# Two mixture-of-experts feed-forward passes around causal ALiBi multi-query attention

A Trainium2 kernel in raw Bass, and a series of changes to it. Each change is traced through the code, then its result is given.

The kernel takes 1024 tokens through a routed FFN, causal attention with 32 heads over one shared key and value, and the routed FFN again. Each engine runs its own instruction stream, and counting semaphores are the ordering between streams. Attention goes batch by batch: PE computes masked scores, DVE takes row maxima, and the scores are computed again transposed with the maxima subtracted, so that ACT's `Exp` writes `pr`, PE's `weigh` multiplies it by the values and DVE's `normalise` divides by the weight sums. Queries, keys and maxima are split into three bf16 parts, stored to DRAM and loaded back as rows of `qside` and `kT`. The FFN and attention buffers are overlapping views of one `arena`, and PSUM banks are shared between phases by number.

## The inputs

The reference program's inputs, by name, type and shape:

~~~text
L0_attn_hidden_states: float32 [4, 256, 512]
L0_attn_Wqkv: float32 [512, 544]
L0_attn_Wo: float32 [512, 512]
L0_ffn_router_w: float32 [512, 16]
L0_ffn_router_b: float32 [16]
L0_ffn_router_bias: float32 [16]
L0_ffn_ew1: float32 [16, 512, 128]
L0_ffn_eb1: float32 [16, 128]
L0_ffn_ew2: float32 [16, 512, 128]
L0_ffn_eb2: float32 [16, 128]
L0_ffn_ew3: float32 [16, 128, 512]
L0_ffn_eb3: float32 [16, 512]
L0_ffn_sw1: float32 [512, 256]
L0_ffn_sb1: float32 [256]
L0_ffn_sw2: float32 [512, 256]
L0_ffn_sb2: float32 [256]
L0_ffn_sw3: float32 [256, 512]
L0_ffn_sb3: float32 [512]
~~~

## The kernel

This version passes the check below. Parts that the changes do not touch are left out, as marked.

~~~python
from contextlib import ExitStack
import numpy as np
import concourse.bass as bass
from concourse import mybir
from concourse.alu_op_type import AluOpType as ALU
F32 = mybir.dt.float32
BF16 = mybir.dt.bfloat16
I32 = mybir.dt.int32
U32 = mybir.dt.uint32
ACT = mybir.ActivationFunctionType
AX_X = mybir.AxisListType.X
ds = bass.ds
P = 128
BATCH, SEQ, DIM = 4, 256, 512
TOKENS = BATCH * SEQ
NT = TOKENS // P
KC = DIM // P
E, GROUPS, INTER = 16, 4, 128
SHARED = 256
CHOICES = 2
JOBS = CHOICES * TOKENS // P + E - 1
JP = 32
HEADS, HD = 32, 16
QT = SEQ // P
NEG = -1e30
EPS = 1e-5
QPART = (0, 0, 0, 1, 1, 2)
KPART = (0, 1, 2, 0, 1, 0)
R_ALIBI = len(QPART) * HD
R_MAX = R_ALIBI + 6
ROWS = R_MAX + 3
C_ID, C_IOTA, C_PIDX, C_TILE, C_END = 0, 128, 256, 257, 273
B_UP, B_ONE, B_ID, B_MASK, B_END = 0, 128, 256, 384, 640
def bf16_parts(a):
    parts, rest = [], a.astype(np.float64)
    for _ in range(3):
        bits = rest.astype(np.float32).view(np.uint32)
        bits = (bits + 0x7FFF + ((bits >> 16) & 1)) & np.uint32(0xFFFF0000)
        part = bits.astype(np.uint32).view(np.float32)
        parts.append(part)
        rest = rest - part
    return np.stack(parts)
def shape_constants():
    i = np.arange(P)
    const_f = np.zeros((P, C_END), np.float32)
    const_f[:, C_ID:C_ID + P] = np.eye(P)
    const_f[:, C_IOTA:C_IOTA + P] = i[None, :]
    const_f[:, C_PIDX] = i
    const_f[:, C_TILE:C_TILE + CHOICES * NT] = np.tile(np.arange(NT) * P, CHOICES)[None, :]
    const_b = np.zeros((P, B_END), np.float32)
    const_b[:, B_UP:B_UP + P] = i[:, None] < i[None, :]
    const_b[:, B_ONE:B_ONE + P] = 1.0
    const_b[:, B_ID:B_ID + P] = np.eye(P)
    later = np.where(i[None, :] <= i[:, None], 0.0, NEG)
    const_b[:, B_MASK:B_MASK + 2 * P] = np.concatenate([later, later.T], 1)
    slopes = (2.0 ** (-2.0 ** (-(np.log2(HEADS) - 3)))) ** np.arange(1, HEADS + 1, dtype=np.float64)
    slopes = slopes.astype(np.float32).astype(np.float64)
    pos = np.arange(SEQ, dtype=np.float64)
    rows_q = np.concatenate([
        np.broadcast_to(bf16_parts(slopes)[:, :, None], (3, HEADS, SEQ)),
        bf16_parts(-slopes[:, None] * pos[None, :])]).astype(np.float32)
    rows_k = np.concatenate([np.tile(pos, (3, 1)), np.ones((6, SEQ))]).astype(np.float32)
    return {"const_f": const_f, "const_b": const_b, "rows_q": np.ascontiguousarray(rows_q), "rows_k": rows_k}
def build(nc, x_in, wqkv_in, wo_in, rw_in, rb_in, rbias_in, ew1, eb1, ew2, eb2, ew3, eb3,
          sw1, sb1, sw2, sb2, sw3, sb3, const_f, const_b, rows_q, rows_k, out):
    with ExitStack() as ctx:
        def sb(name, shape, dt=F32):
            return ctx.enter_context(nc.sbuf_tensor(name, shape, dt))
        sems = {}
        def sem(name):
            if name not in sems:
                sems[name] = ctx.enter_context(nc.semaphore(name))
            return sems[name]
        xn_dram = nc.dram_tensor("xn_dram", (TOKENS, DIM), F32).ap()
        y_dram = nc.dram_tensor("y_dram", (JOBS * P, DIM), F32).ap()
        b12_dram = nc.dram_tensor("b12_dram", (3, E + 2, 2 * INTER), BF16).ap()
        q_dram = nc.dram_tensor("q_dram", (2, 3, DIM, SEQ), BF16).ap()
        k_dram = nc.dram_tensor("k_dram", (2, 3, HD, SEQ), BF16).ap()
        m_dram = nc.dram_tensor("m_dram", (2, 3, QT * HEADS, P), BF16).ap()
# ... lines 80 to 83 left out
        sw3s = sb("sw3s", [P, SHARED // P, DIM])
        wqkv = sb("wqkv", [P, KC, DIM + 2 * HD])
        wo = sb("wo", [P, KC, DIM])
        rw = sb("rw", [P, KC, E])
        cf = sb("cf", [P, C_END])
        cb = sb("cb", [P, B_END], BF16)
        b12x = sb("b12x", [3, (E + 2) * 2 * INTER], BF16)
        eb3x = sb("eb3x", [E + 1, DIM])
        rbc = sb("rbc", [P, 2, E])
        neghalf = sb("neghalf", [P, NT])
        st = sb("st", [P, NT, 6])
        mv = sb("mv", [P, NT, 2])
        varE = sb("varE", [P, NT])
        rstd = sb("rstd", [P, NT])
        ident = cf[:, C_ID:C_ID + P]
        iota = cf[:, C_IOTA:C_IOTA + P]
        upper = cb[:, B_UP:B_UP + P]
        ones = cb[:, B_ONE:B_ONE + P]
        identb = cb[:, B_ID:B_ID + P]
        mask = cb[:, None, B_MASK:B_MASK + P].to_broadcast([P, 2, P])
        mask_t = cb[:, None, B_MASK + P:B_MASK + 2 * P].to_broadcast([P, 2, P])
        WORDS = 13570
        arena = sb("arena", [P, WORDS])
        used = {"ffn": 0, "att": 0}
        def view(kind, shape, dt=F32, at=None):
            n = int(np.prod(shape[1:]))
            words = n if dt != BF16 else (n + 1) // 2
            if at is None:
                at = used[kind]
                used[kind] += words
                assert used[kind] <= WORDS, (kind, used[kind])
            v = arena[0:shape[0], at:at + words]
            if dt != F32:
                v = v.bitcast(dt)
            if len(shape) == 2:
                return v
            names = "abcd"[:len(shape) - 1]
            return v.rearrange(f"p ({' '.join(names)}) -> p {' '.join(names)}",
                               **{c: s for c, s in zip(names, shape[1:])})
        xn = view("ffn", [P, 2, DIM])
        used["att"] = used["ffn"]
        xnT = view("ffn", [P, NT, KC, P])
        xg = view("ffn", [P, 2, DIM])
# ... lines 127 to 158 left out
        sjf = view("ffn", [P, 2, CHOICES * NT])
        listf = view("ffn", [P, JP])
        listu = view("ffn", [P, JP], U32)
        jexf = view("ffn", [1, JP])
        jex = view("ffn", [1, JP], I32)
        jcmp = view("ffn", [1, JP, E], at=yg_at + CHOICES * NT * P // 2 + CHOICES * NT * JP)
        qside = view("att", [P, 2, HEADS, SEQ], BF16)
        kT = view("att", [P, 2, SEQ], BF16)
        xaT_at = used["att"]
        xaT = view("att", [P, KC, SEQ])
        pr_at = used["att"]
        pr = view("att", [P, 2, 3 * 2 * P])
        qp = view("att", [P, 3, KC, SEQ], BF16, at=pr_at)
        qr = view("att", [P, SEQ])
        kp = view("att", [HD, 3, SEQ], BF16)
        kr = qr[0:HD, :]
        vv = view("att", [P, 2, QT, HD + 1])
        rec = view("att", [P, 2, QT, 2])
        m3 = view("att", [P, HEADS, 3])
        nm = view("att", [P, QT, HEADS])
        mr = view("att", [QT * HEADS, P])
        mp = view("att", [QT * HEADS, 3, P], BF16)
        attn = xn
        aT = view("att", [P, KC, P], at=xaT_at)
        ps = ctx.enter_context(nc.psum_tensor("ps", [P, 8, 512], F32))
        PS_GU, PS_HT, PS_Y, PS_XT, PS_MISC = 0, 2, 3, 5, 7
        ps_logit = ps[:, PS_MISC, 0:NT * E].rearrange("p (t e) -> p t e", e=E)
        ps_rank = ps[:, PS_MISC, 128:256].rearrange("p (t e) -> p t e", e=E)
        ps_count = ps[:, PS_MISC, 256:256 + E]
        ps_list = ps[:, PS_MISC, 288:288 + 2 * JP]
        PS_ST, PS_S, PS_O, PS_A = 0, 4, 6, 7
        def bc(ap, shape):
            return ap.to_broadcast(shape)
        b12f = hT[0:E + 2, 0, :]
        b12p = ysb[0:E + 2, 0, 0:3 * INTER].bitcast(BF16).rearrange("p (k f) -> p k f", k=3)
        block = ctx.enter_context(nc.Block())
        def ffn_sp(f):
            for t in range(NT):
                sp_ = nc.sync
                sp_.wait_ge(sem(f"xn{f}"), t + 1)
                sp_.dma_start(xn_dram[t * P:(t + 1) * P, :], xn[:, t % 2, :]).then_inc(sem(f"xn_out{f}_{t % 2}"), 16)
            def store(j, par):
                nc.sync.wait_ge(sem(f"y_sb{f}"), j + 1)
                nc.sync.dma_start(y_dram[ds(j * P, P), :], ysb[:, par, :]).then_inc(sem(f"y_out{f}_{par}"), 16)
            with nc.sync.Fori(0, JOBS // 2) as i:
                store(2 * i, 0)
                store(2 * i + 1, 1)
            store(JOBS - 1, 0)
        def att_sp():
            def q_rows(b):
                p = b % 2
                nc.sync.wait_ge(sem("q_parts"), 3 * KC * (b + 1))
                for k in range(3):
                    nc.sync.dma_start(q_dram[p, k].rearrange("(c p) t -> p c t", p=P), qp[:, k]).then_inc(sem(f"q_out{p}"), 16)
                nc.sync.wait_ge(sem("k_parts"), 3 * (b + 1))
                nc.sync.dma_start(k_dram[p].rearrange("k d t -> d k t"), kp[:]).then_inc(sem(f"q_out{p}"), 16)
                nc.sync.wait_ge(sem(f"q_out{p}"), 64 * (b // 2 + 1))
                if b >= 2:
                    nc.sync.wait_ge(sem("st_done"), HEADS // 2 * (b - 1))
                for r in range(6):
                    nc.sync.dma_start(qside[r * HD:(r + 1) * HD, p],
                                      q_dram[p, QPART[r]].rearrange("(h d) t -> d h t", d=HD)).then_inc(sem(f"q_in{p}"), 16)
                    nc.sync.dma_start(kT[r * HD:(r + 1) * HD, p], k_dram[p, KPART[r]]).then_inc(sem(f"q_in{p}"), 16)
            def m_rows(b):
                p = b % 2
                nc.sync.wait_ge(sem("m_parts"), 3 * (b + 1))
                nc.sync.dma_start(m_dram[p].rearrange("k r q -> r k q"), mp[:]).then_inc(sem(f"m_out{p}"), 16)
                nc.sync.wait_ge(sem(f"m_out{p}"), 16 * (b // 2 + 1))
                for q in range(QT):
                    nc.sync.dma_start(qside[R_MAX:ROWS, p, :, q * P:(q + 1) * P],
                                      m_dram[p, :, q * HEADS:(q + 1) * HEADS, :]).then_inc(sem(f"m_in{p}"), 16)
            q_rows(0)
            q_rows(1)
            m_rows(0)
            for b in range(BATCH):
                if b + 1 < BATCH:
                    m_rows(b + 1)
                if b + 2 < BATCH:
                    q_rows(b + 2)
        @block.sync
# ... lines 239 to 282 left out
        def att_pool():
            pool = nc.gpsimd
            pool.wait_ge(sem("final0"), NT)
            for p in range(2):
                pool.dma_start(qside[R_ALIBI:R_MAX, p], rows_q).then_inc(sem("rows_in"), 16)
                pool.dma_start(kT[R_ALIBI:ROWS, p], rows_k).then_inc(sem("rows_in"), 16)
            for b in range(BATCH):
                pool.wait_ge(sem("a_var"), b + 1)
                pool.tensor_tensor(rstd[:, 2 * b:2 * b + 2], varE[:, 2 * b:2 * b + 2], neghalf[:, 0:2], ALU.pow).then_inc(sem("a_rstd"), 1)
        @block.gpsimd
        def _(pool):
            pool.dma_start(cb[:], const_b).then_inc(sem("cb_in"), 16)
            pool.memset(neghalf[:], -0.5).then_inc(sem("neghalf"), 1)
            pool.wait_ge(sem("neghalf"), 1)
            ffn_pool(0)
            att_pool()
            ffn_pool(1)
        def ffn_act(f):
# ... lines 301 to 318 left out
            def gather_copy(j, par):
                act.wait_ge(sem(f"xgt{f}"), j + 1)
                act.copy(xgT[:, par].rearrange("p c q -> p (c q)"), ps[:, PS_XT + par, :]).then_inc(sem(f"xgT{f}"), 1)
            def silu(j, par):
                act.wait_ge(sem(f"gu{f}"), j + 1)
                act.activation(sg[:, par, 0:INTER], ps[:, PS_GU + par, 0:INTER], ACT.Silu).then_inc(sem(f"silu{f}"), 1)
            def h_copy(j, par):
                act.wait_ge(sem(f"ht{f}"), j + 1)
                act.copy(hT[:, par, 0:INTER], ps[:, PS_HT, P * par:P * par + P]).then_inc(sem(f"hT{f}"), 1)
            def body(j, par, last=False):
                h_copy(j - 1, 1 - par)
                silu(j, par)
                if not last:
                    gather_copy(j + 1, 1 - par)
            gather_copy(0, 0)
            silu(0, 0)
            gather_copy(1, 1)
            with act.Fori(0, JOBS // 2 - 1) as i:
                body(2 * i + 1, 1)
                body(2 * i + 2, 0)
            body(JOBS - 2, 1)
            body(JOBS - 1, 0, last=True)
            h_copy(JOBS - 1, 0)
        def att_act():
            act = nc.scalar
            def qkv(b):
                for c in range(4):
                    act.wait_ge(sem("a_xt"), 4 * b + c + 1)
                    act.copy(xaT[:, :, (c // 2) * P:(c // 2 + 1) * P][:, 2 * (c % 2):2 * (c % 2) + 2, :],
                             ps[:, PS_ST + c % 4, 0:2 * P].rearrange("p (c q) -> p c q", c=2)).then_inc(sem("a_xaT"), 1)
                if b >= 1:
                    act.wait_ge(sem(f"q_out{(b - 1) % 2}"), 64 * ((b - 1) // 2 + 1))
                for c in range(KC):
                    act.wait_ge(sem("a_q"), KC * b + c + 1)
                    act.copy(qp[:, 0, c, :], ps[:, PS_ST + c, 0:SEQ]).then_inc(sem("q1"), 1)
                act.wait_ge(sem("a_k"), b + 1)
                act.mul(kp[:, 0, :], ps[0:HD, PS_S, 0:SEQ], HD ** -0.5).then_inc(sem("k1"), 1)
            def out_proj(b):
                for q in range(QT):
                    act.wait_ge(sem("a_at"), QT * b + q + 1)
                    if q >= 1 or b >= 1:
                        act.wait_ge(sem("a_wo"), QT * b + q)
                    act.copy(aT[:].rearrange("p c q -> p (c q)"), ps[:, PS_A, :]).then_inc(sem("a_aT"), 1)
            def exp(n, par):
                act.wait_ge(sem("st_done"), n + 1)
                act.activation(pr[:, par, :], ps[:, PS_ST + 2 * par:PS_ST + 2 * par + 2, :].rearrange("p a b -> p (a b)")[:, 0:768],
                               ACT.Exp).then_inc(sem("exp"), 1)
            qkv(0)
            qkv(1)
            for b in range(BATCH):
                if b > 0:
                    act.wait_ge(sem("pv"), 16 * b)
                nb = min(b + 1, BATCH - 1)
                act.wait_ge(sem(f"q_out{nb % 2}"), 64 * (nb // 2 + 1))
                exp(16 * b, 0)
                exp(16 * b + 1, 1)
                with act.Fori(1, HEADS // 4) as i:
                    for par in range(2):
                        act.wait_ge(sem("pv"), 16 * b + 2 * i + par - 1)
                        exp(16 * b + 2 * i + par, par)
                out_proj(b)
                if b + 2 < BATCH:
                    qkv(b + 2)
        @block.scalar
        def _(act):
            act.dma_start(sw12[:, :, 0:SHARED], sw1.rearrange("(c p) f -> p c f", p=P)).then_inc(sem("sw_in"), 16)
            act.dma_start(sw12[:, :, SHARED:], sw2.rearrange("(c p) f -> p c f", p=P)).then_inc(sem("sw_in"), 16)
            act.dma_start(sw3s[:], sw3.rearrange("(c p) d -> p c d", p=P)).then_inc(sem("sw_in"), 16)
            for e in range(E):
# ... lines 388 to 395 left out
        def ffn_dve(f):
# ... lines 397 to 399 left out
            def link(ins):
                count[0] += 1
                ins.then_inc(chain, 1)
                dve.wait_ge(chain, count[0])
            for t in range(NT):
                if f == 0 and t % (NT // 2) == 0:
                    dve.wait_ge(sem(f"x_in{t // (NT // 2)}"), 16)
                if f == 1 and t == 0:
                    dve.wait_ge(sem("att_x"), NT)
                ins = dve.bn_stats(st[:, t, :], x[:, t, :])
# ... lines 410 to 421 left out
            def logits():
                if f == 0:
                    dve.wait_ge(sem("small_in"), 96)
                dve.wait_ge(sem(f"logit{f}"), 1)
                link(dve.tensor_tensor(lg[:], ps_logit, bc(rbc[:, 0:1, :], [P, NT, E]), ALU.add))
                link(dve.tensor_reduce(red[:], lg[:], AX_X, ALU.max))
                dve.tensor_tensor(lg[:], lg[:], bc(red[:, :, None], [P, NT, E]), ALU.subtract).then_inc(sem(f"lg{f}"), 1)
            def scores():
                dve.wait_ge(sem(f"rexp{f}"), 1)
                link(dve.tensor_reduce(red[:], t16[:], AX_X, ALU.add))
                link(dve.reciprocal(red[:], red[:]))
                link(dve.tensor_tensor(t16[:], t16[:], bc(red[:, :, None], [P, NT, E]), ALU.mult))
                link(dve.tensor_tensor(sc[:], t16[:], bc(rbc[:, 1:2, :], [P, NT, E]), ALU.add))
# ... lines 435 to 465 left out
            def gates():
                dve.memset(gate[:], 1.0)
                dve.tensor_tensor(t16[:], oh[:, 1], bc(etop[:, :, 1:2], [P, NT, E]), ALU.mult)
                link(dve.tensor_tensor(lg[:], oh[:, 0], bc(etop[:, :, 0:1], [P, NT, E]), ALU.mult))
                dve.tensor_tensor(gate[:, :, 0:E], lg[:], t16[:], ALU.add).then_inc(sem(f"gate{f}"), 1)
            def slots():
# ... lines 472 to 483 left out
                link(dve.tensor_reduce(jexf[:], jcmp[:], AX_X, ALU.add))
                dve.tensor_scalar(jex[:], jexf[:], float(E - 1), None, ALU.min).then_inc(sem(f"jex{f}"), 1)
                link(dve.tensor_tensor(cnt[:, 3, :], cnt[:, a, :], cnt[:, 0, :], ALU.subtract))
                link(dve.tensor_scalar(cnt[:, 3, :], cnt[:, 3, :], float(P), None, ALU.mult))
# ... lines 488 to 504 left out
            def token_list():
                dve.wait_ge(sem(f"listed{f}"), 1)
                link(dve.tensor_copy(listf[:], ps_list[:, 0:JP]))
                dve.tensor_tensor(listu[:], listf[:], ps_list[:, JP:], ALU.add).then_inc(sem(f"list{f}"), 1)
# ... lines 509 to 533 left out
            def gated(j, par):
                dve.wait_ge(sem(f"silu{f}"), j + 1)
                dve.tensor_tensor(hh[:, par, 0:INTER], ps[:, PS_GU + par, INTER:2 * INTER], sg[:, par, 0:INTER], ALU.mult).then_inc(sem(f"h{f}"), 1)
            def rows_out(j, par, first=False):
                dve.wait_ge(sem(f"y{f}"), j + 1)
                if not first:
                    dve.wait_ge(sem(f"y_out{f}_{par}"), first_stores(j, par))
                dve.tensor_copy(ysb[:, par, :], ps[:, PS_Y + par, :]).then_inc(sem(f"y_sb{f}"), 1)
            def first_stores(j, par):
                return 8 * (j - par)
# ... lines 544 to 547 left out
            rows_out(1, 1, first=True)
            with dve.Fori(1, JOBS // 2) as i:
                gated(2 * i + 1, 1)
                rows_out(2 * i, 0)
# ... lines 552 to 561 left out
        def att_dve():
# ... lines 563 to 565 left out
            def link(ins):
                count[0] += 1
                ins.then_inc(chain, 1)
                dve.wait_ge(chain, count[0])
            dve.wait_ge(sem("final0"), NT)
            link(dve.memset(vv[:], 1.0))
            for b in range(BATCH):
                for t in (2 * b, 2 * b + 1):
                    ins = dve.bn_stats(st[:, t, :], x[:, t, :])
# ... lines 575 to 579 left out
            def qkv(b):
# ... lines 581 to 589 left out
                for c in range(KC):
                    dve.wait_ge(sem("q1"), KC * b + c + 1)
                    dve.wait_ge(sem("q_parts"), 3 * (KC * b + c))
                    link(dve.tensor_tensor(qr[:], ps[:, PS_ST + c, 0:SEQ], qp[:, 0, c, :], ALU.subtract))
                    link(dve.tensor_copy(qp[:, 1, c, :], qr[:]))
                    dve.tensor_tensor(qp[:, 2, c, :], qr[:], qp[:, 1, c, :], ALU.subtract).then_inc(sem("q_parts"), 3)
                dve.wait_ge(sem("k1"), b + 1)
                dve.wait_ge(sem("q_parts"), 3 * KC * (b + 1))
                link(dve.scalar_tensor_tensor(out=kr[:], in0=ps[0:HD, PS_S, 0:SEQ], scalar=HD ** -0.5, in1=kp[:, 0, :],
                                              op0=ALU.mult, op1=ALU.subtract))
                link(dve.tensor_copy(kp[:, 1, :], kr[:]))
                dve.tensor_tensor(kp[:, 2, :], kr[:], kp[:, 1, :], ALU.subtract).then_inc(sem("k_parts"), 3)
                dve.wait_ge(sem("a_v"), b + 1)
                dve.tensor_copy(vv[:, b % 2, :, 0:HD], ps[:, PS_S + 1, 0:QT * HD].rearrange("p (t d) -> p t d", t=QT)).then_inc(sem("v_in"), 1)
            def block_maxima(b, g):
                dve.wait_ge(sem("s_done"), 16 * b + g + 1)
                dve.tensor_reduce(m3[:, ds(2 * g, 2), :], ps[:, PS_S:PS_S + 2, 0:3 * P].rearrange("p h (n k) -> p h n k", n=3),
                                  AX_X, ALU.max).then_inc(sem("s_max"), 1)
            def maxima(b):
                dve.wait_ge(sem("s_max"), 16 * (b + 1))
                if b >= 1:
                    dve.wait_ge(sem("m_t"), b)
                link(dve.tensor_tensor(m3[:, :, 1], m3[:, :, 1], m3[:, :, 2], ALU.max))
                dve.tensor_scalar(nm[:, 0, :], m3[:, :, 0], -1.0, None, ALU.mult)
                dve.tensor_scalar(nm[:, 1, :], m3[:, :, 1], -1.0, None, ALU.mult).then_inc(sem("m_nm"), 1)
                dve.wait_ge(sem("m_t"), b + 1)
                if b >= 1:
                    dve.wait_ge(sem(f"m_out{(b - 1) % 2}"), 16 * ((b - 1) // 2 + 1))
                src = ps[0:QT * HEADS, PS_O, 0:P]
                link(dve.tensor_copy(mp[:, 0, :], src))
                link(dve.tensor_tensor(mr[:], src, mp[:, 0, :], ALU.subtract))
                link(dve.tensor_copy(mp[:, 1, :], mr[:]))
                dve.tensor_tensor(mp[:, 2, :], mr[:], mp[:, 1, :], ALU.subtract).then_inc(sem("m_parts"), 3)
            def normalise(n, g, par):
                o = ps[:, PS_O + par, 0:QT * 2 * (HD + 1)].rearrange("p (t h d) -> p t h d", t=QT, h=2)
                dve.wait_ge(sem("pv"), n + 1)
                dve.reciprocal(rec[:, par], o[:, :, :, HD]).then_inc(sem("a_rec"), 1)
                dve.wait_ge(sem("a_rec"), n + 1)
                dve.tensor_tensor(attn[:, :, ds(g * 2 * HD, 2 * HD)].rearrange("p t (h d) -> p t h d", h=2), o[:, :, :, 0:HD],
                                  bc(rec[:, par, :, :, None], [P, QT, 2, HD]), ALU.mult).then_inc(sem("normed"), 1)
            qkv(0)
            qkv(1)
            with dve.Fori(0, HEADS // 2) as g:
                block_maxima(0, g)
            maxima(0)
            for b in range(BATCH):
                if b + 1 < BATCH:
                    block_maxima(b + 1, 0)
                    if b >= 1:
                        dve.wait_ge(sem("a_at"), QT * b)
                with dve.Fori(0, HEADS // 4 - 1) as i:
                    for par in range(2):
                        normalise(16 * b + 2 * i + par, 2 * i + par, par)
                        if b + 1 < BATCH:
                            block_maxima(b + 1, 2 * i + par + 1)
                normalise(16 * b + 14, 14, 0)
                if b + 1 < BATCH:
                    block_maxima(b + 1, 15)
                normalise(16 * b + 15, 15, 1)
                if b + 1 < BATCH:
                    maxima(b + 1)
                for q in range(QT):
                    dve.wait_ge(sem("a_wo"), QT * b + q + 1)
                    dve.tensor_tensor(x[:, QT * b + q, :], ps[:, PS_O, :], x[:, QT * b + q, :], ALU.add).then_inc(sem("att_x"), 1)
                if b + 2 < BATCH:
                    qkv(b + 2)
        @block.vector
# ... lines 657 to 671 left out
        def ffn_pe(f):
            pe = nc.tensor
            def logit(t):
                pe.wait_ge(sem(f"xnT{f}"), t + 1)
                for c in range(KC):
                    ins = pe.matmul(ps_logit[:, t, :], xnT[:, t, c, :], rw[:, c, :], start=(c == 0), stop=(c == KC - 1))
                if t == NT - 1:
                    ins.then_inc(sem(f"logit{f}"), 1)
            for t in range(NT):
# ... lines 681 to 683 left out
                for c in range(KC):
                    ins = pe.transpose(ps[:, PS_XT + t % 2, c * P:(c + 1) * P], xn[:, t % 2, c * P:(c + 1) * P], ident)
                ins.then_inc(sem(f"xt{f}"), 1)
                if t >= 1:
# ... lines 688 to 693 left out
            def shared_up(t, chunks):
                o = ps[:, PS_GU + t % 2, :]
                if 0 in chunks:
                    if t >= 2:
                        pe.wait_ge(sem(f"s_h{f}"), t - 1)
                    pe.matmul(o, ones[0:3, :], b12x[:, E * 2 * INTER:], start=True, stop=False)
                for c in chunks:
                    ins = pe.matmul(o, xnT[:, t, c, :], sw12[:, c, :], start=False, stop=(c == KC - 1))
                if KC - 1 in chunks:
                    ins.then_inc(sem(f"s_gu{f}"), 1)
            def shared_turn(t):
                pe.wait_ge(sem(f"s_h{f}"), t + 1)
                if t >= 2:
                    pe.wait_ge(sem(f"s_hT{f}"), t - 1)
                for c in range(SHARED // P):
                    ins = pe.transpose(ps[:, PS_HT, (t % 2) * SHARED + c * P:(t % 2) * SHARED + (c + 1) * P],
                                       hh[:, t % 2, c * P:(c + 1) * P], ident)
                ins.then_inc(sem(f"s_ht{f}"), 1)
            def shared_down(t):
                pe.wait_ge(sem(f"s_hT{f}"), t + 1)
                if t >= 2:
                    pe.wait_ge(sem(f"s_x{f}"), t - 1)
                for c in range(SHARED // P):
                    ins = pe.matmul(ps[:, PS_Y + t % 2, :], hT[:, t % 2, c * P:(c + 1) * P], sw3s[:, c, :],
                                    start=(c == 0), stop=(c == SHARED // P - 1))
                ins.then_inc(sem(f"s_z{f}"), 1)
            def ranks():
                pe.wait_ge(sem(f"taken{f}"), 1)
                pe.matmul(ps_rank, upper, taken[:], start=True, stop=True)
                for t in range(NT - 1):
                    n = NT - 1 - t
                    pe.matmul(ps_rank[:, t + 1:, :], ones, bc(taken[:, t:t + 1, :], [P, n, E]), start=False, stop=True,
                              skip_group_check=True)
                for t in range(NT):
                    ins = pe.matmul(ps_count, ones, taken[:, t, :], start=(t == 0), stop=(t == NT - 1))
                ins.then_inc(sem(f"rank{f}"), 1)
            def listing():
                pe.wait_ge(sem(f"onehot{f}"), 1)
                n = CHOICES * NT
                for k in range(n):
                    ins = pe.matmul(ps_list, onehot_p[:, k, :], onehot_j[:, k].rearrange("p a j -> p (a j)"),
                                    start=(k == 0), stop=(k == n - 1))
                ins.then_inc(sem(f"listed{f}"), 1)
# ... lines 737 to 750 left out
            for n in range(NT // 2):
# ... lines 752 to 757 left out
                for t in range(2 * n, 2 * n + 2):
                    pe.wait_ge(sem(f"s_x{f}"), NT - 1 + t % 2)
                    if t >= 2:
                        pe.wait_ge(sem(f"c_x{f}"), t - 1)
                    pe.matmul(ps[:, PS_Y + t % 2, :], gateT[:, t % 2, :], eb3x[:], start=True, stop=True).then_inc(sem(f"c{f}"), 1)
            if f == 0:
                pe.wait_ge(sem("ew_in"), 16 * 3 * E)
            pe.wait_ge(sem(f"jex{f}"), 1)
            pe.wait_ge(sem(f"gateT{f}"), NT // 2)
            def turn(j, par, n):
                pe.wait_ge(sem(f"xg{f}_{par}"), n)
                for c in range(KC):
                    ins = pe.transpose(ps[:, PS_XT + par, c * P:(c + 1) * P], xg[:, par, c * P:(c + 1) * P], ident)
                ins.then_inc(sem(f"xgt{f}"), 1)
            def up(j, par, first=False):
                e = pe.value_load(jex[0:1, ds(j, 1)], min_val=0, max_val=E - 1)
                pe.wait_ge(sem(f"xgT{f}"), j + 1)
                if not first:
                    pe.wait_ge(sem(f"h{f}"), j - 1)
                o = ps[:, PS_GU + par, 0:2 * INTER]
                pe.matmul(o, ones[0:3, :], b12x[:, ds(e * 2 * INTER, 2 * INTER)], start=True, stop=False)
                for c in range(KC):
                    ins = pe.matmul(o, xgT[:, par, c, :], w12[:, ds(e, 1), c, :], start=False, stop=(c == KC - 1))
                ins.then_inc(sem(f"gu{f}"), 1)
                return e
            def h_turn(j, par):
                pe.wait_ge(sem(f"h{f}"), j + 1)
                pe.transpose(ps[:, PS_HT, P * par:P * par + P], hh[:, par, 0:INTER], ident).then_inc(sem(f"ht{f}"), 1)
            def down(j, par, first=False):
                e = pe.value_load(jex[0:1, ds(j, 1)], min_val=0, max_val=E - 1)
                pe.wait_ge(sem(f"hT{f}"), j + 1)
                if not first:
                    pe.wait_ge(sem(f"y_sb{f}"), j - 1)
                pe.matmul(ps[:, PS_Y + par, :], hT[:, par, 0:INTER], w3[:, ds(e, 1), :], start=True, stop=True).then_inc(sem(f"y{f}"), 1)
            turn(0, 0, 16)
            up(0, 0, first=True)
            turn(1, 1, 16)
            h_turn(0, 0)
            pe.wait_ge(sem(f"c_x{f}"), NT)
            up(1, 1, first=True)
            turn(2, 0, 32)
            down(0, 0, first=True)
            h_turn(1, 1)
            up(2, 0)
            turn(3, 1, 32)
            down(1, 1, first=True)
            with pe.Fori(1, JOBS // 2 - 1) as i:
                h_turn(2 * i, 0)
                up(2 * i + 1, 1)
# ... lines 807 to 812 left out
            L = JOBS // 2 - 1
# ... lines 814 to 822 left out
        def att_pe():
            pe = nc.tensor
            pe.wait_ge(sem("aw_in"), 32)
            def qkv(b):
                for c in range(4):
                    q, half = c // 2, c % 2
                    pe.wait_ge(sem("a_xn"), QT * b + q + 1)
                    if b == 1:
                        pe.wait_ge(sem("q_parts"), 3 * (c + 1))
                    if b >= 2 and c == 0:
                        pe.wait_ge(sem("exp"), 16 * (b - 1))
                    for k in range(2):
                        ins = pe.transpose(ps[:, PS_ST + c, k * P:(k + 1) * P], xn[:, q, (2 * half + k) * P:(2 * half + k + 1) * P], ident)
                    ins.then_inc(sem("a_xt"), 1)
                pe.wait_ge(sem("a_xaT"), 4 * (b + 1))
                for c in range(KC):
                    for k in range(KC):
                        ins = pe.matmul(ps[:, PS_ST + c, 0:SEQ], wqkv[:, k, c * P:(c + 1) * P], xaT[:, k, :], start=(k == 0), stop=(k == KC - 1))
                    ins.then_inc(sem("a_q"), 1)
                if b == 1:
                    pe.wait_ge(sem("v_in"), 1)
                if b >= 2:
                    pe.wait_ge(sem("s_max"), 16 * b)
                for k in range(KC):
                    ins = pe.matmul(ps[0:HD, PS_S, 0:SEQ], wqkv[:, k, DIM:DIM + HD], xaT[:, k, :], start=(k == 0), stop=(k == KC - 1))
                ins.then_inc(sem("a_k"), 1)
                for q in range(QT):
                    for k in range(KC):
                        ins = pe.matmul(ps[:, PS_S + 1, q * HD:(q + 1) * HD], xaT[:, k, q * P:(q + 1) * P], wqkv[:, k, DIM + HD:],
                                        start=(k == 0), stop=(k == KC - 1))
                ins.then_inc(sem("a_v"), 1)
            def scores(b, g):
                p = b % 2
                for hh_ in range(2):
                    h = 2 * g + hh_
                    o = ps[:, PS_S + hh_, :]
                    pe.matmul(o.rearrange("p (n k) -> p n k", k=P)[:, 0:3:2, :], identb, mask, start=True, stop=True)
                    pe.matmul(o[:, 0:P], qside[0:R_MAX, p, ds(h, 1), 0:P], kT[0:R_MAX, p, 0:P], start=False, stop=True, skip_group_check=True)
                    ins = pe.matmul(o[:, P:3 * P], qside[0:R_MAX, p, ds(h, 1), P:2 * P], kT[0:R_MAX, p, :], start=False, stop=True, skip_group_check=True)
                ins.then_inc(sem("s_done"), 1)
            def scores_t(b, g, par):
                p = b % 2
                o = ps[:, PS_ST + 2 * par:PS_ST + 2 * par + 2, :]
                pe.matmul(o[:, 0, :].rearrange("p (h q) -> p h q", h=2)[:, :, 0:P], identb, mask_t, start=True, stop=True)
                pe.matmul(o[:, 0, :], kT[0:ROWS, p, 0:P], qside[0:ROWS, p, ds(2 * g, 2), :], start=False, stop=True,
                          skip_group_check=True)
                pe.matmul(o[:, 1, 0:2 * P], identb, mask_t, start=True, stop=True)
                pe.matmul(o[:, 1, 0:2 * P], kT[0:ROWS, p, P:2 * P], qside[0:ROWS, p, ds(2 * g, 2), P:2 * P],
                          start=False, stop=True, skip_group_check=True).then_inc(sem("st_done"), 1)
            def weigh(b, n, par):
                pe.wait_ge(sem("exp"), n + 1)
                o = ps[:, PS_O + par, 0:QT * 2 * (HD + 1)].rearrange("p (t h d) -> p t h d", t=QT, h=2)
                k0 = pr[:, par, 0:2 * SEQ].rearrange("p (h q) -> p h q", h=2)
                k1 = pr[:, par, 2 * SEQ:].rearrange("p (h q) -> p h q", h=2)
                for h in range(2):
                    pe.matmul(o[:, 0, h, :], k0[:, h, 0:P], vv[:, b % 2, 0, :], start=True, stop=True)
                    pe.matmul(o[:, 1, h, :], k0[:, h, P:], vv[:, b % 2, 0, :], start=True, stop=False)
                    ins = pe.matmul(o[:, 1, h, :], k1[:, h, :], vv[:, b % 2, 1, :], start=False, stop=True)
                ins.then_inc(sem("pv"), 1)
            def max_turn(b):
                pe.wait_ge(sem("m_nm"), b + 1)
                if b >= 1:
                    pe.wait_ge(sem("normed"), 16 * b - 1)
                pe.transpose(ps[0:QT * HEADS, PS_O, 0:P], nm[:].rearrange("p t h -> p (t h)"), ident).then_inc(sem("m_t"), 1)
            def out_proj(b):
                pe.wait_ge(sem("normed"), 16 * (b + 1))
                if b + 1 < BATCH:
                    pe.wait_ge(sem("m_parts"), 3 * (b + 2))
                for q in range(QT):
                    if q >= 1:
                        pe.wait_ge(sem("a_aT"), QT * b + q)
                    for c in range(KC):
                        ins = pe.transpose(ps[:, PS_A, c * P:(c + 1) * P], attn[:, q, c * P:(c + 1) * P], ident)
                    ins.then_inc(sem("a_at"), 1)
                    pe.wait_ge(sem("a_aT"), QT * b + q + 1)
                    if q >= 1:
                        pe.wait_ge(sem("att_x"), QT * b + q)
                    for c in range(KC):
                        ins = pe.matmul(ps[:, PS_O, :], aT[:, c, :], wo[:, c, :], start=(c == 0), stop=(c == KC - 1))
                    ins.then_inc(sem("a_wo"), 1)
            qkv(0)
# ... lines 904 to 907 left out
            scores(0, 0)
            with pe.Fori(1, HEADS // 2) as g:
                pe.wait_ge(sem("s_max"), g)
                scores(0, g)
            max_turn(0)
            for b in range(BATCH):
                nxt = b + 1 < BATCH
                n0 = 16 * b
                if b >= 1:
                    pe.wait_ge(sem("att_x"), QT * b)
                if nxt:
                    pe.wait_ge(sem(f"q_in{(b + 1) % 2}"), 192 * ((b + 1) // 2 + 1))
                    pe.wait_ge(sem("s_max"), n0 + 16)
                    pe.wait_ge(sem("v_in"), min(b + 2, BATCH))
                pe.wait_ge(sem(f"q_parts"), 3 * KC * min(b + 2, BATCH))
                pe.wait_ge(sem(f"m_in{b % 2}"), 32 * (b // 2 + 1))
                def group(g, par, lag):
                    scores_t(b, g, par)
                    if lag:
                        weigh(b, n0 + g - 1, 1 - par)
                    if nxt:
                        if lag:
                            pe.wait_ge(sem("s_max"), n0 + 16 + g)
                        scores(b + 1, g)
                def freed(n):
                    pe.wait_ge(sem("exp"), n - 1)
                    if not (type(n) is int and n < 3):
                        pe.wait_ge(sem("normed"), n - 2)
                group(0, 0, False)
                group(1, 1, True)
                for g in (2, 3):
                    freed(n0 + g)
                    group(g, g % 2, True)
                with pe.Fori(2, HEADS // 4) as i:
                    for par in range(2):
                        freed(n0 + 2 * i + par)
                        group(2 * i + par, par, True)
                pe.wait_ge(sem("normed"), n0 + 14)
                weigh(b, n0 + 15, 1)
                if nxt:
                    max_turn(b + 1)
                out_proj(b)
                if b + 2 < BATCH:
                    qkv(b + 2)
        @block.tensor
        def _(pe):
            pe.wait_ge(sem("small_in"), 96)
            ffn_pe(0)
            att_pe()
            ffn_pe(1)
_INS = ['L0_attn_hidden_states', 'L0_attn_Wqkv', 'L0_attn_Wo', 'L0_ffn_router_w', 'L0_ffn_router_b', 'L0_ffn_router_bias',
        'L0_ffn_ew1', 'L0_ffn_eb1', 'L0_ffn_ew2', 'L0_ffn_eb2', 'L0_ffn_ew3', 'L0_ffn_eb3',
        'L0_ffn_sw1', 'L0_ffn_sb1', 'L0_ffn_sw2', 'L0_ffn_sb2', 'L0_ffn_sw3', 'L0_ffn_sb3']
def kernel(**inputs):
    import numpy as _np
    import concourse.bacc as _bacc
    from concourse import mybir as _mybir
    from concourse.bass_utils import run_bass_kernel_spmd as _run
    nc = _bacc.Bacc("TRN2", target_bir_lowering=False, num_devices=1)
    arrays, args = {}, []
    named = {name: _np.ascontiguousarray(inputs[name]) for name in _INS}
    named.update(shape_constants())
    for name, a in named.items():
# ... lines 971 to 973 left out
        args.append(nc.dram_tensor(f"in_{name}_dram", a.shape, _mybir.dt.from_np(a.dtype), kind="ExternalInput").ap())
    args.append(nc.dram_tensor("out_0_dram", (TOKENS, DIM), _mybir.dt.float32, kind="ExternalOutput").ap())
    build(nc, *args)
    r = _run(nc, [arrays], core_ids=[0])
    return r.results[0]["out_0_dram"].reshape(BATCH, SEQ, DIM)
~~~

## The check

Each version is built for the chip and then run in the instruction-level simulator with its race detector on. The run must end, and the outputs must be finite and agree with the reference within bounds. A version can fail by a data race (a PSUM bank conflict among them), a semaphore race, a deadlock, NaN or inf, wrong values, a read of memory that it has not written, or a refusal by the build. The simulator fills memory that was never written with NaN and refuses most reads of bytes that still belong to an earlier tile.

## Change 1, to the kernel above

~~~diff
--- before.py
+++ after.py
@@ -30,7 +30,7 @@
 R_MAX = R_ALIBI + 6
 ROWS = R_MAX + 3
 C_ID, C_IOTA, C_PIDX, C_TILE, C_END = 0, 128, 256, 257, 273
-B_UP, B_ONE, B_ID, B_MASK, B_END = 0, 128, 256, 384, 640
+B_UP, B_ONE, B_ID, B_MASK, B_END = 0, 128, 256, 384, 768
 def bf16_parts(a):
     parts, rest = [], a.astype(np.float64)
     for _ in range(3):
@@ -52,7 +52,7 @@
     const_b[:, B_ONE:B_ONE + P] = 1.0
     const_b[:, B_ID:B_ID + P] = np.eye(P)
     later = np.where(i[None, :] <= i[:, None], 0.0, NEG)
-    const_b[:, B_MASK:B_MASK + 2 * P] = np.concatenate([later, later.T], 1)
+    const_b[:, B_MASK:B_MASK + 3 * P] = np.concatenate([later, 0 * later, later], 1)
     slopes = (2.0 ** (-2.0 ** (-(np.log2(HEADS) - 3)))) ** np.arange(1, HEADS + 1, dtype=np.float64)
     slopes = slopes.astype(np.float32).astype(np.float64)
     pos = np.arange(SEQ, dtype=np.float64)
@@ -100,8 +100,7 @@
         upper = cb[:, B_UP:B_UP + P]
         ones = cb[:, B_ONE:B_ONE + P]
         identb = cb[:, B_ID:B_ID + P]
-        mask = cb[:, None, B_MASK:B_MASK + P].to_broadcast([P, 2, P])
-        mask_t = cb[:, None, B_MASK + P:B_MASK + 2 * P].to_broadcast([P, 2, P])
+        maskrow = cb[:, B_MASK:B_MASK + 3 * P]
         WORDS = 13570
         arena = sb("arena", [P, WORDS])
         used = {"ffn": 0, "att": 0}
@@ -615,13 +614,13 @@
                 dve.wait_ge(sem("m_t"), b + 1)
                 if b >= 1:
                     dve.wait_ge(sem(f"m_out{(b - 1) % 2}"), 16 * ((b - 1) // 2 + 1))
-                src = ps[0:QT * HEADS, PS_O, 0:P]
+                src = ps[0:QT * HEADS, PS_A, 0:P]
                 link(dve.tensor_copy(mp[:, 0, :], src))
                 link(dve.tensor_tensor(mr[:], src, mp[:, 0, :], ALU.subtract))
                 link(dve.tensor_copy(mp[:, 1, :], mr[:]))
                 dve.tensor_tensor(mp[:, 2, :], mr[:], mp[:, 1, :], ALU.subtract).then_inc(sem("m_parts"), 3)
             def normalise(n, g, par):
-                o = ps[:, PS_O + par, 0:QT * 2 * (HD + 1)].rearrange("p (t h d) -> p t h d", t=QT, h=2)
+                o = ps[:, PS_O, par * 256:par * 256 + QT * 2 * (HD + 1)].rearrange("p (t h d) -> p t h d", t=QT, h=2)
                 dve.wait_ge(sem("pv"), n + 1)
                 dve.reciprocal(rec[:, par], o[:, :, :, HD]).then_inc(sem("a_rec"), 1)
                 dve.wait_ge(sem("a_rec"), n + 1)
@@ -856,22 +855,19 @@
                 for hh_ in range(2):
                     h = 2 * g + hh_
                     o = ps[:, PS_S + hh_, :]
-                    pe.matmul(o.rearrange("p (n k) -> p n k", k=P)[:, 0:3:2, :], identb, mask, start=True, stop=True)
+                    pe.matmul(o[:, 0:3 * P], identb, maskrow, start=True, stop=True)
                     pe.matmul(o[:, 0:P], qside[0:R_MAX, p, ds(h, 1), 0:P], kT[0:R_MAX, p, 0:P], start=False, stop=True, skip_group_check=True)
                     ins = pe.matmul(o[:, P:3 * P], qside[0:R_MAX, p, ds(h, 1), P:2 * P], kT[0:R_MAX, p, :], start=False, stop=True, skip_group_check=True)
                 ins.then_inc(sem("s_done"), 1)
             def scores_t(b, g, par):
                 p = b % 2
                 o = ps[:, PS_ST + 2 * par:PS_ST + 2 * par + 2, :]
-                pe.matmul(o[:, 0, :].rearrange("p (h q) -> p h q", h=2)[:, :, 0:P], identb, mask_t, start=True, stop=True)
-                pe.matmul(o[:, 0, :], kT[0:ROWS, p, 0:P], qside[0:ROWS, p, ds(2 * g, 2), :], start=False, stop=True,
-                          skip_group_check=True)
-                pe.matmul(o[:, 1, 0:2 * P], identb, mask_t, start=True, stop=True)
+                pe.matmul(o[:, 0, :], kT[0:ROWS, p, 0:P], qside[0:ROWS, p, ds(2 * g, 2), :], start=True, stop=True)
                 pe.matmul(o[:, 1, 0:2 * P], kT[0:ROWS, p, P:2 * P], qside[0:ROWS, p, ds(2 * g, 2), P:2 * P],
-                          start=False, stop=True, skip_group_check=True).then_inc(sem("st_done"), 1)
+                          start=True, stop=True).then_inc(sem("st_done"), 1)
             def weigh(b, n, par):
-                pe.wait_ge(sem("exp"), n + 1)
-                o = ps[:, PS_O + par, 0:QT * 2 * (HD + 1)].rearrange("p (t h d) -> p t h d", t=QT, h=2)
+                pe.wait_ge(sem("masked"), n + 1)
+                o = ps[:, PS_O, par * 256:par * 256 + QT * 2 * (HD + 1)].rearrange("p (t h d) -> p t h d", t=QT, h=2)
                 k0 = pr[:, par, 0:2 * SEQ].rearrange("p (h q) -> p h q", h=2)
                 k1 = pr[:, par, 2 * SEQ:].rearrange("p (h q) -> p h q", h=2)
                 for h in range(2):
@@ -881,9 +877,9 @@
                 ins.then_inc(sem("pv"), 1)
             def max_turn(b):
                 pe.wait_ge(sem("m_nm"), b + 1)
-                if b >= 1:
-                    pe.wait_ge(sem("normed"), 16 * b - 1)
-                pe.transpose(ps[0:QT * HEADS, PS_O, 0:P], nm[:].rearrange("p t h -> p (t h)"), ident).then_inc(sem("m_t"), 1)
+                if b >= 2:
+                    pe.wait_ge(sem("a_aT"), QT * (b - 1))
+                pe.transpose(ps[0:QT * HEADS, PS_A, 0:P], nm[:].rearrange("p t h -> p (t h)"), ident).then_inc(sem("m_t"), 1)
             def out_proj(b):
                 pe.wait_ge(sem("normed"), 16 * (b + 1))
                 if b + 1 < BATCH:
@@ -929,18 +925,13 @@
                         if lag:
                             pe.wait_ge(sem("s_max"), n0 + 16 + g)
                         scores(b + 1, g)
-                def freed(n):
-                    pe.wait_ge(sem("exp"), n - 1)
-                    if not (type(n) is int and n < 3):
-                        pe.wait_ge(sem("normed"), n - 2)
                 group(0, 0, False)
                 group(1, 1, True)
-                for g in (2, 3):
-                    freed(n0 + g)
-                    group(g, g % 2, True)
-                with pe.Fori(2, HEADS // 4) as i:
+                with pe.Fori(1, HEADS // 4) as i:
                     for par in range(2):
-                        freed(n0 + 2 * i + par)
+                        n = n0 + 2 * i + par
+                        pe.wait_ge(sem("exp"), n - 1)
+                        pe.wait_ge(sem("normed"), n - 2)
                         group(2 * i + par, par, True)
                 pe.wait_ge(sem("normed"), n0 + 14)
                 weigh(b, n0 + 15, 1)
~~~

The change drops the mask matmuls from `scores_t`, widens the mask in `scores`, puts both `weigh` outputs in bank `PS_O`, moves the `max_turn` transpose to `PS_A`, and makes `weigh` wait on `masked`. Two things are to be checked: whether `masked` is raised to `n + 1` by some engine for every `weigh`, and whether the entries of `pr` for later keys are zero when `weigh` reads them.

`weigh` now opens with `pe.wait_ge(sem("masked"), n + 1)`, and the diff supplies no increment for it; `exp` still raises `exp`. The first `weigh` stands in `group(1, 1, True)`, behind `scores_t(0, 0, 0)`. ACT's `exp(0, 0)` needs `st_done` at 1 and nothing from `masked`, so the first `Exp` runs before that wait matters. The same holds for the shared bank `PS_O`, where `weigh` n + 1 can write while `normalise` n reads: both need a `weigh`.

`scores_t` now writes unmasked scores. The ALiBi rows add slope × (k − q), and the rows from `R_MAX` subtract a maximum that `scores` took with later keys masked. Head 0's slope is 2^(-0.25), or 0.841, so query 0 and key 127 get a bias of +106.8, while query 0's maximum contains key 0 alone.

An fp32 exponential overflows past 88.7. Head 0's bias passes that for every k − q of 106 or more, 253 pairs in each diagonal block. `Exp` produces inf where `pr` should hold zeros.

Verdict: it produces NaN or inf.

Result: the version produced NaN or inf.

~~~text
NonfiniteError: dt.float32@ps_set:[[4096, 128], [1, 768]]_acted has 511 nonfinite elements, 0.5198160807291667%
~~~

## Change 2, to the kernel above

~~~diff
--- before.py
+++ after.py
@@ -368,8 +368,6 @@
             for b in range(BATCH):
                 if b > 0:
                     act.wait_ge(sem("pv"), 16 * b)
-                nb = min(b + 1, BATCH - 1)
-                act.wait_ge(sem(f"q_out{nb % 2}"), 64 * (nb // 2 + 1))
                 exp(16 * b, 0)
                 exp(16 * b + 1, 1)
                 with act.Fori(1, HEADS // 4) as i:
@@ -929,18 +927,13 @@
                         if lag:
                             pe.wait_ge(sem("s_max"), n0 + 16 + g)
                         scores(b + 1, g)
-                def freed(n):
-                    pe.wait_ge(sem("exp"), n - 1)
-                    if not (type(n) is int and n < 3):
-                        pe.wait_ge(sem("normed"), n - 2)
                 group(0, 0, False)
                 group(1, 1, True)
-                for g in (2, 3):
-                    freed(n0 + g)
-                    group(g, g % 2, True)
-                with pe.Fori(2, HEADS // 4) as i:
+                with pe.Fori(1, HEADS // 4) as i:
                     for par in range(2):
-                        freed(n0 + 2 * i + par)
+                        n = n0 + 2 * i + par
+                        pe.wait_ge(sem("exp"), n - 1)
+                        pe.wait_ge(sem("normed"), n - 2)
                         group(2 * i + par, par, True)
                 pe.wait_ge(sem("normed"), n0 + 14)
                 weigh(b, n0 + 15, 1)
~~~

The change removes the `q_out` wait before the first `exp` of each batch and folds the `freed` waits into one loop that starts at 1. Two things are to be checked: whether `st_done` still orders each write of `pr` after the DMA reads of `qp` that share its words, and whether the loop's `exp` and `normed` waits cover every group that `freed` covered.

`pr` and `qp` both start at `pr_at` and both take 1536 words. `exp(n, par)` waits for `st_done` at n + 1. Before its first `scores_t` of batch b, for b from 0 to 2, PE waits for `q_in{(b + 1) % 2}` at `192 * ((b + 1) // 2 + 1)`, twelve loads per batch. SP issues those loads behind its wait for `q_out{p}` at 64 per batch, the full count of three `qp` stores and one `kp` store. So `st_done` in batch b follows the end of batch b + 1's reads of `qp`; batch 3 has no newer stores than those covered in batch 2. ACT's `qkv(b + 2)` refills `qp` behind batch b's `exp` calls.

`freed` served groups 2 and 3, then 4 to 15. The new loop makes seven trips of two groups, 2 to 15, with `exp` at n − 1 and `normed` at n − 2. Only n = 2 gains a wait, for `normed` at 0, which holds at once. `exp` n − 2 has left the score banks and `normalise` n − 3 the bank that `weigh` n − 1 overwrites.

Verdict: it passes the check.

Result: the version passed the check.

## Change 3, on top of change 2

~~~diff
--- before.py
+++ after.py
@@ -368,6 +368,8 @@
             for b in range(BATCH):
                 if b > 0:
                     act.wait_ge(sem("pv"), 16 * b)
+                nb = min(b + 1, BATCH - 1)
+                act.wait_ge(sem(f"q_out{nb % 2}"), 64 * (nb // 2 + 1))
                 exp(16 * b, 0)
                 exp(16 * b + 1, 1)
                 with act.Fori(1, HEADS // 4) as i:
@@ -613,7 +615,7 @@
                 dve.wait_ge(sem("m_t"), b + 1)
                 if b >= 1:
                     dve.wait_ge(sem(f"m_out{(b - 1) % 2}"), 16 * ((b - 1) // 2 + 1))
-                src = ps[0:QT * HEADS, PS_O, 0:P]
+                src = ps[0:QT * HEADS, PS_A, 0:P]
                 link(dve.tensor_copy(mp[:, 0, :], src))
                 link(dve.tensor_tensor(mr[:], src, mp[:, 0, :], ALU.subtract))
                 link(dve.tensor_copy(mp[:, 1, :], mr[:]))
~~~

The change restores the `q_out` wait before the first `exp` of each batch and makes `maxima` read its transposed maxima from bank `PS_A`. Two things are to be checked: whether the bank that `src` names holds the transpose `max_turn` signals with `m_t`, and whether `out_proj` leaves that bank alone until `m_parts` shows the reads are done.

`max_turn` transposes `nm` into `ps[0:QT * HEADS, PS_O, 0:P]`, bank 6, and raises `m_t`. `maxima` waits for `m_t` and then copies 64 partitions by 128 columns of bank 7 into `mp`, which `m_rows` delivers as the minus-maximum rows of `qside`. The signal belongs to one bank and the read to another. In batch 0 bank 7 is also `PS_MISC`, where `ps_logit` spans those columns.

`out_proj` waits for `m_parts` at `3 * (b + 2)` before it transposes into `PS_A`, so the reads are undisturbed; their contents are wrong.

For `maxima(1)`, `weigh(0, 15, 1)` has filled columns 0 to 67 of bank 7. Column 67 is head 31's weight sum, since `vv` ends in a column of 1.0. On partition p it adds 129 + p weights. The slope is 2^-8, so distance alone gives 101 at p = 0 and more later, and each positive stale shift from batch 0 multiplies that. Such a sum now enters batch 1's scores in place of a minus maximum. fp32 `Exp` overflows past 88.7, so `Exp` over the `PS_ST` banks yields inf.

Verdict: it produces NaN or inf.

Result: the version produced NaN or inf.

~~~text
NonfiniteError: dt.float32@ps_set:[[4096, 128], [1, 768]]_acted has 2677 nonfinite elements, 2.723185221354167%
~~~

## Change 4, on top of change 2

~~~diff
--- before.py
+++ after.py
@@ -368,6 +368,8 @@
             for b in range(BATCH):
                 if b > 0:
                     act.wait_ge(sem("pv"), 16 * b)
+                nb = min(b + 1, BATCH - 1)
+                act.wait_ge(sem(f"q_out{nb % 2}"), 64 * (nb // 2 + 1))
                 exp(16 * b, 0)
                 exp(16 * b + 1, 1)
                 with act.Fori(1, HEADS // 4) as i:
@@ -869,7 +871,7 @@
                           start=False, stop=True, skip_group_check=True).then_inc(sem("st_done"), 1)
             def weigh(b, n, par):
                 pe.wait_ge(sem("exp"), n + 1)
-                o = ps[:, PS_O + par, 0:QT * 2 * (HD + 1)].rearrange("p (t h d) -> p t h d", t=QT, h=2)
+                o = ps[:, PS_O, par * 256:par * 256 + QT * 2 * (HD + 1)].rearrange("p (t h d) -> p t h d", t=QT, h=2)
                 k0 = pr[:, par, 0:2 * SEQ].rearrange("p (h q) -> p h q", h=2)
                 k1 = pr[:, par, 2 * SEQ:].rearrange("p (h q) -> p h q", h=2)
                 for h in range(2):
~~~

The change restores the `q_out` wait before the first `exp` of each batch and makes `weigh` write both parities into halves of bank `PS_O`. Two things are to be checked: whether `normalise` reads, for each `par`, the bank and columns that `weigh` wrote, and whether the `normed` waits keep `weigh` and `normalise` in order now that both parities share a bank.

`weigh` now writes bank 6 for both parities: columns 0 to 67 for `par` 0, columns 256 to 323 for `par` 1. `normalise` still takes `ps[:, PS_O + par, 0:QT * 2 * (HD + 1)]`. Parity 0 matches. Parity 1 reads bank 7, which `weigh` no longer writes, so its input is stale; that fault needs `normalise(1, 1, 1)` and lies behind the first pair.

`normalise(0, 0, 0)` waits for `pv` at 1 and lets `dve.reciprocal` read bank 6. PE meanwhile runs `scores(1, 1)`, whose `s_max` wait of 17 is met by `block_maxima(1, 0)`, ahead of `normalise` on DVE. In group 2, PE waits for `exp` at 1 and `normed` at 0, and `weigh` 1 waits for `exp` at 2. None of these needs `normalise` 0 to finish.

So `weigh` 1 can write bank 6 while DVE reads it, with nothing between them. The Trainium skill's page "PSUM — Partial Sum Buffer" says two engines on one bank and quadrant at the same time collide even at disjoint columns, so the pair can fail on the chip as well. This is a data race.

Verdict: it fails with a data race.

Result: the version failed with a data race.

~~~text
PsumBankConflict: PSUM bank conflict (core 0): DVE READ(ps) and the earlier PE WRITE(ps) both use PSUM bank 6, partitions 0-31, and nothing orders them: the earlier instruction is PE instruction #730 and engine DVE is only synchronized with PE instructions through #714. Two engines may not access one 2048-byte PSUM bank within the same 32-partition quadrant at the same time, reads included and whether or not their bytes overlap (here partitions 0-127 on PE and 0-127 on DVE): the bank is one single-ported RAM per partition and the hardware does not arbitrate. On trn2 the NEFF runs to completion and NRT reports TRAINIUM_NC_ERROR_TYPE_PSUM_COLLISION (NRT_EXEC_COMPLETED_WITH_ERR, code 1004), a colliding read can return corrupted data and a colliding Activation or DVE write is mostly dropped; measured for every pairing of a PE write, an Activation read or write and a DVE read or write in one block, clean across quadrants and across banks. Order the two with a semaphore wait, or put them on different banks. (neuron-cc's scheduler fences such pairs, in a pass concourse does not run; Tile serializes the accesses to each PSUM bank.)
[cut]
~~~

## Change 5, on top of change 2

~~~diff
--- before.py
+++ after.py
@@ -368,6 +368,8 @@
             for b in range(BATCH):
                 if b > 0:
                     act.wait_ge(sem("pv"), 16 * b)
+                nb = min(b + 1, BATCH - 1)
+                act.wait_ge(sem(f"q_out{nb % 2}"), 64 * (nb // 2 + 1))
                 exp(16 * b, 0)
                 exp(16 * b + 1, 1)
                 with act.Fori(1, HEADS // 4) as i:
~~~

The change puts back, in `att_act`, the `q_out` wait that precedes the first two `exp` calls of each batch. Two things are to be checked: whether `q_rows` can raise `q_out` to each awaited count without needing an `exp` that stands behind the wait, and whether every DMA read of `qp` has ended before `exp` writes `pr` over the same words.

ACT's wait for batch b names `nb = min(b + 1, BATCH - 1)`. `q_rows(nb)` stores once `q_parts` reaches 12 × (nb + 1) and `k_parts` 3 × (nb + 1), both raised by DVE from `qkv(nb)`. ACT's part of that stands ahead of the wait: `qkv(1)` before batch 0, `qkv(2)` at the end of batch 0, `qkv(3)` at the end of batch 1. On SP, `q_rows(2)` stands behind `m_rows(1)` and `q_rows(3)` behind `m_rows(2)`. Those need `maxima(1)` and `maxima(2)`, which DVE reaches after normalising batches 0 and 1. Every `exp` they need is already behind ACT, and batch 3 repeats batch 2's count. No circle closes.

`qp` and `pr` share 1536 words. Each batch adds 64 to its parity's `q_out`: three `qp` stores and one `kp` store at 16 each. The waits ask for 64, 128, 128 and 128, the full totals, which the Trainium skill's page "DMA: Bandwidth & Descriptors" requires before data counts as landed. Batch 0's stores are covered by the `q_out0` wait in `qkv(1)`. All reads of `qp` end before `exp` writes.

Verdict: it passes the check.

Result: the version passed the check.
